# A change to a kernel

A Trainium2 kernel in raw Bass. Each change is traced through the code before it is run; then its result is given, and at the end why.

## The inputs

From the reference program:

~~~python
kernel_name = 'mk_conv_attn_hybrid_d4_conv_nhwc256_r4_d57b45'
~~~

The reference program's inputs, by name, type and shape:

~~~text
x: float32 [32, 16, 16, 64]
L0_conv_Wq: float32 [64, 64]
L0_conv_bq: float32 [64]
L0_conv_Wk: float32 [64, 64]
L0_conv_bk: float32 [64]
L0_conv_Wv: float32 [64, 64]
L0_conv_bv: float32 [64]
L0_conv_Wo: float32 [64, 64]
L0_conv_bo: float32 [64]
L0_conv_logit_scale: float32 [8, 1, 1]
L0_conv_cpb_w1: float32 [128, 2]
L0_conv_cpb_b1: float32 [128]
L0_conv_cpb_w2: float32 [8, 128]
L1_conv_Wr: float32 [64, 16]
L1_conv_br: float32 [16]
L1_conv_gamma: float32 [16]
L1_conv_beta: float32 [16]
L1_conv_mean: float32 [16]
L1_conv_var: float32 [16]
L1_conv_Ws: float32 [16, 144]
L1_conv_bs: float32 [144]
L1_conv_Wi: float32 [64, 64]
L1_conv_bi: float32 [64]
L2_attn_W_qkv: float32 [64, 192]
L2_attn_b_qkv: float32 [192]
L2_attn_W_out: float32 [64, 64]
L2_attn_b_out: float32 [64]
L2_ffn_Wr: float32 [64, 8]
L2_ffn_br: float32 [8]
L2_ffn_W1: float32 [8, 64, 128]
L2_ffn_b1: float32 [8, 128]
L2_ffn_W2: float32 [8, 128, 64]
L2_ffn_b2: float32 [8, 64]
L2_ffn_gamma: float32 [64]
L2_ffn_beta: float32 [64]
L3_attn_w_norm1: float32 [64]
L3_attn_w_qkv: float32 [64, 192]
L3_attn_w_out: float32 [64, 64]
L3_attn_b_out: float32 [64]
L3_attn_w_norm2: float32 [64]
L3_ffn_router_w: float32 [8, 64]
L3_ffn_w1: float32 [8, 682, 64]
L3_ffn_w2: float32 [8, 64, 682]
L3_ffn_w3: float32 [8, 682, 64]
~~~

## The kernel

This version passes the check below. Parts that the changes do not touch are left out, as marked.

~~~python
import concourse.bass as bass
from concourse import mybir
from contextlib import ExitStack
import numpy as np
F32, F16 = mybir.dt.float32, mybir.dt.float16
I32, U32 = mybir.dt.int32, mybir.dt.uint32
ALU = mybir.AluOpType
ACT = mybir.ActivationFunctionType
AX = mybir.AxisListType.X
B, HH, WW, C = 32, 16, 16, 64
HALF = B // 2
N = HH * WW
P = 2 * C
COLS = HALF * N
CHUNK = 512
NCH = COLS // CHUNK
# ... lines 17 to 27 left out
TILES = COLS // 128
# ... lines 29 to 47 left out
M = {n: i for i, n in enumerate(MATS)}
V = {n: i for i, n in enumerate(VECS)}
# ... lines 50 to 97 left out
TURN = {op: (name, i, len(ops)) for name, ops in CHUNKS.items() for i, op in enumerate(ops)}
def network(nc, xw_d, xi_d, mats_d, vecs_d, feats_d, cw1_d, wmask_d, taps_d, wexp_d,
            w1l2_d, w2l2_d, w1l3_d, w3l3_d, w2l3_d, out_d, slots_d, results_d):
    with ExitStack() as ctx:
# ... lines 102 to 104 left out
        def S(step):
            name = PLACE.get(step, (step, 0))[0]
            if name not in sems:
                sems[name] = nc.alloc_semaphore(name)
            return sems[name]
        def when(step, n):
            return S(step), PLACE.get(step, (step, 0))[1] + n
# ... lines 112 to 116 left out
        X = sb("X", [P, COLS])
        A = sb("A", [P, COLS])
        T1 = sb("T1", [P, COLS])
        T2X = sb("T2", [P, COLS + TILES * 2])
# ... lines 121 to 130 left out
        index = ctx.enter_context(nc.sbuf_tensor("index", [P, 2, 2 * TILES], U32))
# ... lines 132 to 238 left out
        def gn_scalar(act, t):
# ... lines 240 to 242 left out
            nc.scalar.activation(grs, gsd, ACT.Exp, scale=-0.5).then_inc(S(t + "_rs"), 1)
# ... lines 244 to 266 left out
        def ln_scalar(act, t, eps):
            act.preload_act_table_set("natural_log_exp_and_others")
            def rstd(c):
# ... lines 270 to 272 left out
                nc.scalar.activation(ch(T2, c), ch(T2, c), ACT.Exp, scale=-0.5).then_inc(S(t + "_rstd"), 1)
# ... lines 274 to 283 left out
        def rms_scalar(act, t, src, ready, eps):
# ... lines 285 to 287 left out
            for c in range(NCH):
# ... lines 289 to 291 left out
                nc.scalar.activation(ch(T2, c), ch(T2, c), ACT.Exp, scale=-0.5).then_inc(S(t + "_rstd"), 1)
# ... lines 293 to 378 left out
        gates5 = small[:, 0:128].rearrange("p (k n) -> p k n", k=2)
# ... lines 380 to 388 left out
        G5 = [t.rearrange("p (n c) -> p n c", c=C) for t in (A[:, :], X[:, :])]
        xtokn = T4.rearrange("p (n c) -> p n c", c=C)
# ... lines 391 to 406 left out
        def _(sp):
            sp.dma_start(T2[0:2, 0:TBL], feats_d).then_inc(S("loaded_feats"), 16)
            sp.dma_start(cw1, cw1_d).then_inc(S("loaded_feats"), 16)
            sp.dma_start(vecs[:, :], vecs_d).then_inc(S("loaded_vecs"), 16)
            sp.dma_start(mats[:, 0:EARLY, :], mats_d[:, 0:EARLY, :]).then_inc(S("loaded_early"), 16)
            for i in range(4):
                cut = slice(i * COLS // 4, (i + 1) * COLS // 4)
                sp.dma_start(T1[:, cut], xw_d[:, cut]).then_inc(S(f"loaded_xw_{i}"), 16)
            sp.dma_start(wmask, wmask_d).then_inc(S("loaded_wmask"), 16)
            sp.dma_start(mats[:, EARLY:, :], mats_d[:, EARLY:, :]).then_inc(S("loaded_mats"), 16)
            sp.dma_start(X[:, :], xi_d).then_inc(S("loaded_xi"), 16)
            sp.wait_ge(*when("l0_pv", PAIRS))
            sp.dma_start(taps, taps_d).then_inc(S("loaded_taps"), 16)
            sp.dma_start(wexp, wexp_d).then_inc(S("loaded_taps"), 16)
            sp.wait_ge(*when("loaded_taps", 32))
            sp.dma_start(w1l2, w1l2_d).then_inc(S("loaded_l2"), 16)
            sp.dma_start(w2l2, w2l2_d).then_inc(S("loaded_l2"), 16)
            sp.wait_ge(*when("loaded_l2", 32))
            sp.wait_ge(*when("l2_split", 4))
            sp.wait_ge(*when("tap_summed", NCH * KK))
            for i in range(2 * E):
                if i >= 2:
                    sp.wait_ge(*when("ups_split", 2 * (i - 1)))
                sp.dma_start(WS5[i % 2], (w1l3_d, w3l3_d)[i % 2][:, i // 2, :]).then_inc(S(f"loaded_l3_{i % 2}"), 16)
            sp.wait_ge(*when("y3_kept", HALF))
            for e in range(E):
                i = 2 * E + e
                sp.wait_ge(*when("ups_split", 2 * (i - 1)))
                sp.dma_start(WS5[i % 2][0:HB, 0:NHB * C], w2l3_d[:, e, :, :].rearrange("p k c -> p (k c)")) \
                    .then_inc(S(f"loaded_l3_{i % 2}"), 16)
            sp.wait_ge(*when("zeros5", 2))
            empty = zeros5.bitcast(F16).rearrange("p (e v) -> p e v", e=E)
            sp.dma_start(slots_d[E * CAP:E * CAP + EMPTY * SLOTS, :].rearrange("(t p i) v -> p t (i v)", p=P, i=SUB),
                         empty[:, 0:EMPTY, :]).then_inc(S("slots_empty"), 16)
            sp.wait_ge(*when("pads5", 1))
            for e in range(E):
                row = sp.value_load(pads5[0:1, e:e + 1], min_val=e * CAP, max_val=e * CAP + 2 * COLS)
                sp.dma_start(slots_d[bass.ds(row, SLOTS), :].rearrange("(p i) v -> p (i v)", i=SUB),
                             empty[:, e, :]).then_inc(S("slots_empty"), 16)
            sp.wait_ge(*when("slots_empty", 16 * (E + 1)))
            for k in range(2):
                for q in range(2):
                    sp.wait_ge(*when(f"sent_{k}_{q}", 16 * 4 * NCH))
            sp.wait_ge(*when("tiles5", 1))
            def load5(t, s):
                if later(t, 2):
                    sp.wait_ge(*when("turned5", t - 1))
                    sp.wait_ge(*when("ids5", t - 1))
                row = sp.value_load(rows5t[0:1, bass.ds(t, 1)], min_val=0, max_val=E * CAP + (EMPTY - 1) * SLOTS)
                sp.dma_start(XS[s], slots_d[bass.ds(row, SLOTS), :].rearrange("(p i) v -> p i v", i=SUB)) \
                    .then_inc(S(f"loaded_xs_{s}"), 16)
            for t in range(2):
                load5(t, t)
            for b in range(1, NT // ROUND):
                for r in range(2):
                    load5(b * 2 + r, r)
            load5(NT - 1, 0)
# ... lines 464 to 478 stand in the diff
        def _(pool):
            nc.gpsimd.memset(ident16[:, 128:136], 0.0).then_inc(S("ident16_pad"), 1)
            pool.wait_ge(*when("ident16", 1))
            pool.wait_ge(*when("ident16_pad", 1))
            for o in range(16):
                nc.gpsimd.tensor_copy(shifts[:, o, WT:2 * WT].rearrange("p (y x) -> p y x", x=WS),
                                      shifted(o)).then_inc(S("shifts_1"), 1)
            pool.wait_ge(*when("loaded_early", 16))
            nc.gpsimd.tensor_copy(wv16[:, 0, :], mat("wv0")).then_inc(S("wv_high"), 1)
            pool.wait_ge(*when("wv_high", 1))
            nc.gpsimd.tensor_tensor(wv16[:, 1, :], mat("wv0"), wv16[:, 0, :], ALU.subtract).then_inc(S("wv_low"), 1)
            pool.wait_ge(*when("g0_norm", HALF))
            for c in range(NCH):
                nc.gpsimd.tensor_copy(ch(A16[0], c), ch(A, c)).then_inc(S("a16_high"), 1)
                pool.wait_ge(*when("a16_high", c + 1))
                nc.gpsimd.tensor_tensor(ch(A16[1], c), ch(A, c), ch(A16[0], c), ALU.subtract) \
                    .then_inc(S("a16_low"), 1)
            part = PAIRS * HP * VW // 8
            for i in range(8):
                nc.gpsimd.memset(big[:, i * part:(i + 1) * part], 0.0).then_inc(S("vx_zero"), 1)
            pool.wait_ge(*when("loaded_wmask", 16))
            pool.wait_ge(*when("bias_sum", 4))
            for w in range(NWIN):
                nc.gpsimd.tensor_tensor(ch(T4, w).rearrange("p (h k) -> p h k", h=HEADS),
                                        ch(T4, 7).rearrange("p (h k) -> p h k", h=HEADS),
                                        wmask[:, w, :].unsqueeze(1).broadcast_to([P, HEADS, WT]),
                                        ALU.add).then_inc(S("bm_split"), 1)
                pool.wait_ge(*when("bm_split", 3 * w + 1))
                nc.gpsimd.tensor_copy(BM16[:, w, 0, :], ch(T4, w)).then_inc(S("bm_split"), 1)
                pool.wait_ge(*when("bm_split", 3 * w + 2))
                nc.gpsimd.tensor_tensor(BM16[:, w, 1, :], ch(T4, w), BM16[:, w, 0, :], ALU.subtract) \
                    .then_inc(S("bm_split"), 1)
            def stage_keys(k, w):
                n, s = at(k, 0), w % 2
                if n is None:
                    return
                pool.wait_ge(*when("q_norm", (NCH if not isinstance(n, int) else n // NWIN // 2 + 1)))
                pool.wait_ge(*when("k_norm", (NCH if not isinstance(n, int) else n // NWIN // 2 + 1)))
                reused(pool, "l0_scores", n)
                nc.gpsimd.tensor_tensor(QB[s].rearrange("p (h q) -> p h q", h=2),
                                        T1[:, bass.ds(n * WT, WT)].unsqueeze(1).broadcast_to([P, 2, WT]),
                                        vec("half0", 2).unsqueeze(2).broadcast_to([P, 2, WT]),
                                        ALU.mult).then_inc(S("l0_staged"), 1)
                nc.gpsimd.tensor_tensor(KX[s].rearrange("p (h k) -> p h k", h=HEADS),
                                        T2[:, bass.ds(n * WT, WT)].unsqueeze(1).broadcast_to([P, HEADS, WT]),
                                        hmask.unsqueeze(2).broadcast_to([P, HEADS, WT]),
                                        ALU.mult).then_inc(S("l0_staged"), 1)
            pool.wait_ge(*when("hmask", 1))
            steps(pool, stage_keys, 0)
            pool.wait_ge(*when("v_proj", PAIRS // 4))
            nc.gpsimd.memset(KVSf, 0.0).then_inc(S("kvs_zero"), 1)
            pool.wait_ge(*when("l0_pv", PAIRS))
            nc.gpsimd.memset(PAD[:, :, 0:PH:PH - 1, :], 0.0).then_inc(S("pad_zero"), 1)
            nc.gpsimd.memset(PAD[:, :, 1:1 + HH, 0:PH:PH - 1], 0.0).then_inc(S("pad_zero"), 1)
            pool.wait_ge(*when("loaded_taps", 32))
# ... lines 534 to 574 left out
                    pool.wait_ge(*when("down3", n - 3))
                nc.gpsimd.tensor_tensor(HID_LO[n % 4], HID[n % 4], HID_HI[n % 4], ALU.subtract).then_inc(S("low3"), 1)
            pool.wait_ge(*when("y3_kept", HALF))
            nc.gpsimd.memset(zeros5, 0.0).then_inc(S("zeros5"), 1)
            pool.wait_ge(*when("zeros5", 1))
            nc.gpsimd.tensor_copy(zeros5.bitcast(U32).rearrange("p (m v) -> p m v", v=RW // 2)[:, :, C],
                                  vec("dump0", 8 * SUB)).then_inc(S("zeros5"), 1)
            for i in range(2 * E, 3 * E):
                split5(i)
            def send5(c, k, q):
                if k == 1:
                    ns = slice(8 * c + 4 * q, 8 * c + 4 * q + 4)
                    pool.wait_ge(*when(f"sent_0_{q}", 16 * 4 * (c + 1)))
                    nc.gpsimd.tensor_copy(dest5[:, ns], later5[:, ns]).then_inc(S("dest5_later"), 1)
                    pool.wait_ge(*when("dest5_later", 2 * c + q + 1))
                for n in range(8 * c + 4 * q, 8 * c + 4 * q + 4):
                    pool.indirect_dma_start(
                        slots_d, bass.IndirectOffsetOnAxis(ap=index[:, k, n:n + 1], axis=0),
                        rows5[:, n * RW:(n + 1) * RW], None).then_inc(S(f"sent_{k}_{q}"), 16)
            pool.wait_ge(*when("dest5", 2))
            for c in range(NCH):
                pool.wait_ge(*chunk("rows5_low", c))
                pool.wait_ge(*chunk("index5_1", c))
                send5(c, 0, 0)
                send5(c, 0, 1)
                send5(c, 1, 0)
                send5(c, 1, 1)
            def ids5(t):
                if t >= 4:
                    pool.wait_ge(*when(f"resulted_{t % 2}", 16 * SUB * (t // 2 - 1)))
                pool.wait_ge(*when(f"loaded_xs_{t % 2}", 16 * (t // 2 + 1)))
                nc.gpsimd.tensor_copy(IDS[t % 4], XS[t % 2].bitcast(U32)[:, :, C]).then_inc(S("ids5"), 1)
            def results5(t, subs):
                pool.wait_ge(*when("y5", t + 1))
                pool.wait_ge(*when("ids5", t + 1))
                for i in subs:
                    pool.indirect_dma_start(
                        results_d, bass.IndirectOffsetOnAxis(ap=IDS[t % 4][:, i:i + 1], axis=0),
                        Y5[t % 2][:, i, :], None).then_inc(S(f"resulted_{t % 2}"), 16)
            ids5(0)
            ids5(1)
            def low5_pool(t, k):
                n = t * NHB + k
                pool.wait_ge(*when("high5", n + 1))
                if n >= 3:
                    pool.wait_ge(*when("down5", n - 2))
                nc.gpsimd.tensor_tensor(LO5[k % 3], H5[k % 3], HI5[k % 3], ALU.subtract).then_inc(S("low5_pool"), 1)
            for t in range(NT + 1):
                if t < NT:
                    low5_pool(t, 2)
                if t >= 1:
                    results5(t - 1, (0, 1))
                if t < NT:
                    low5_pool(t, 5)
                if t >= 1:
# ... lines 630 to 648 stand in the diff
            dve.wait_ge(*when("loaded_vecs", 16))
            nc.vector.tensor_tensor(hmask, mats[:, M["head"], 0:64:8], mats[:, M["head"], 64:128:8],
                                    ALU.add).then_inc(S("hmask"), 1)
            nc.vector.tensor_copy(ident16[:, 0:128], mat("ident")).then_inc(S("ident16"), 1)
            nc.vector.tensor_scalar(lsc, vec("ls0"), float(np.log(np.float32(100.0))), None, ALU.min) \
                .then_inc(S("lsc"), 1)
            dve.wait_ge(*when("ident16", 1))
            dve.wait_ge(*when("ident16_pad", 1))
            for o in range(16):
                nc.vector.tensor_copy(shifts[:, o, 0:WT].rearrange("p (y x) -> p y x", x=WS),
                                      shifted(o)).then_inc(S("shifts_0"), 1)
            def bias_entries():
                dve.wait_ge(*when("bias_exp", 1))
                nc.vector.tensor_scalar(zsig, zsig, 1.0, None, ALU.add).then_inc(S("bias_v"), 1)
                dve.wait_ge(*when("bias_v", 1))
                nc.vector.reciprocal(zsig, zsig).then_inc(S("bias_v"), 1)
                dve.wait_ge(*when("bias_v", 2))
                nc.vector.tensor_scalar(zsig, zsig, 16.0, None, ALU.mult).then_inc(S("bias_v"), 1)
                dve.wait_ge(*when("bias_v", 3))
                zs = zsig.rearrange("p (w h) -> p w h", h=HEADS)
                nc.vector.tensor_copy(z16[:, :, 0, :], zs).then_inc(S("bias_z16"), 1)
                dve.wait_ge(*when("bias_z16", 1))
                nc.vector.tensor_tensor(z16[:, :, 1, :], zs, z16[:, :, 0, :], ALU.subtract).then_inc(S("bias_z16"), 1)
            for b in range(HALF):
                if b == HALF // 4:
                    bias_entries()
                if b % 4 == 0:
                    dve.wait_ge(*when(f"loaded_xw_{b // 4}", 16))
                gn_image(dve, "g0", xw3, b)
            for b in range(HALF):
                gn_total(dve, "g0", b)
            gn_vector(dve, "g0", xw3)
            dve.wait_ge(*when("bias_rows", 1))
            for i in range(2):
                rows_ = bank[2 + i][:, :].rearrange("p (k v h) -> p v h k", v=2, h=HEADS)
                to = ch(T4, 7).rearrange("p (h k) -> p h k", h=HEADS)[:, :, 32 * i:32 * i + 32]
                nc.vector.tensor_copy(to, rows_[:, 0]).then_inc(S("bias_sum"), 1)
                dve.wait_ge(*when("bias_sum", 2 * i + 1))
                nc.vector.tensor_tensor(to, to, rows_[:, 1], ALU.add).then_inc(S("bias_sum"), 1)
            for t, T in (("q", T1), ("k", T2)):
                for c in range(NCH):
                    dve.wait_ge(*when(t + "_proj", c + 1))
                    nc.vector.tensor_scalar(ch(T, c), bank[c][:, :], vec(f"b{t}0"), None, ALU.add) \
                        .then_inc(S(t + "_biased"), 1)
                for c in range(NCH):
                    dve.wait_ge(*when(t + "_ssq", c + 1))
                    nc.vector.tensor_scalar(ch(T3, c), bank[c][:, :], 1e-24, 2.0 ** 20, ALU.max, ALU.mult) \
                        .then_inc(S(t + "_clip"), 1)
                if t == "q":
                    dve.wait_ge(*when("qscale", 1))
                for c in range(NCH):
                    dve.wait_ge(*when(t + "_rlen", c + 1))
                    nc.vector.scalar_tensor_tensor(ch(T, c), ch(T3, c), qscale if t == "q" else 1.0, ch(T, c),
                                                   ALU.mult, ALU.mult).then_inc(S(t + "_norm"), 1)
            dve.wait_ge(*when("vx_zero", 8))
            for j in range(2):
                nc.vector.tensor_copy(sum_cols.rearrange("p (h x d) -> p h x d", h=2, x=2)[:, :, j, :],
                                      vec(f"par{j}").unsqueeze(1).broadcast_to([P, 2, DH])) \
# ... lines 707 to 717 left out
            def shift_by_max(n):
# ... lines 719 to 726 left out
                nc.vector.tensor_tensor(sc, biased, rowmax[s].unsqueeze(2).broadcast_to([P, HEADS, WT]),
# ... lines 728 to 808 left out
            for c in range(NCH):
                dve.wait_ge(*when("k2_proj", c + 1))
                nc.vector.tensor_tensor(ch(T1, c).rearrange("p (j n) -> p j n", n=128),
                                        bank[c][:, :].rearrange("p (j n) -> p j n", n=128),
                                        rows[:, 0, :].unsqueeze(1).broadcast_to([P, 4, 128]), ALU.add) \
                    .then_inc(S("k2_biased"), 1)
            for c in range(NCH):
                dve.wait_ge(*when("v2_proj", c + 1))
                nc.vector.tensor_tensor(ch(T3, c).rearrange("p (j n) -> p j n", n=128),
                                        bank[c][:, :].rearrange("p (j n) -> p j n", n=128),
                                        rows[:, 1, :].unsqueeze(1).broadcast_to([P, 4, 128]), ALU.add) \
# ... lines 820 to 829 left out
            for c in range(NCH):
                k = ch(T1, c).rearrange("p (j n) -> p j n", n=64)
                nc.vector.tensor_tensor(k, k, kinv[:, 8 * c:8 * c + 8].unsqueeze(2).broadcast_to([P, 8, 64]),
# ... lines 833 to 838 left out
            for i in range(2):
                dve.wait_ge(*when("kv2", 8 * (i + 1)))
                for h in range(2):
                    q = slice(64 * h, 64 * h + 64)
                    nc.vector.tensor_tensor(KVS[q, 8 * i:8 * i + 8, q], bank[i][q, :].rearrange("p (b n) -> p b n", n=64),
                                            krs[q, 8 * i:8 * i + 8].unsqueeze(2).broadcast_to([64, 8, 64]), ALU.mult) \
# ... lines 845 to 873 left out
            def top2(p, n, probs, work, one1, one2, max1, max2, first):
                def spread(v):
                    return v.unsqueeze(2).broadcast_to([p, n, E])
                rank = vec("rank0", E)[0:p, :].unsqueeze(1).broadcast_to([p, n, E])
# ... lines 878 to 885 left out
            def softmax_vector(p, n, z, m, t):
                link(nc.vector.tensor_reduce(m, z, AX, ALU.max))
                nc.vector.tensor_tensor(z, z, m.unsqueeze(2).broadcast_to([p, n, E]), ALU.subtract) \
# ... lines 889 to 892 left out
                link(nc.vector.tensor_tensor(z, z, m.unsqueeze(2).broadcast_to([p, n, E]), ALU.mult))
# ... lines 894 to 903 left out
            link(nc.vector.tensor_tensor(lg3, lg3, ld[:, 8:16].unsqueeze(1).broadcast_to([HALF, 2, E]), ALU.mult))
# ... lines 905 to 912 left out
            for k, (one, g) in enumerate(((o13, s2a), (o23, s2b))):
                for h in range(2):
                    nc.vector.tensor_tensor(
                        odiag.rearrange("p (b h k e) -> p b h k e", h=2, k=2, e=E)[:, :, h, k, :],
                        eye.unsqueeze(2).broadcast_to([HALF, HALF, E]),
                        one[:, h, :].unsqueeze(1).broadcast_to([HALF, HALF, E]), ALU.mult).then_inc(S("r3_hot"), 1)
                nc.vector.tensor_tensor(kdiag.rearrange("p (b h k) -> p b h k", h=2, k=2)[:, :, :, k],
                                        eye.unsqueeze(2).broadcast_to([HALF, HALF, 2]),
                                        g.unsqueeze(1).broadcast_to([HALF, HALF, 2]), ALU.mult).then_inc(S("r3_hot"), 1)
            dve.wait_ge(*when("r3_hot", 6))
            link(nc.vector.tensor_tensor(o13, o13, s2a.unsqueeze(2).broadcast_to([HALF, 2, E]), ALU.mult))
            link(nc.vector.tensor_tensor(o23, o23, s2b.unsqueeze(2).broadcast_to([HALF, 2, E]), ALU.mult))
            link(nc.vector.tensor_tensor(o13, o13, o23, ALU.add))
            nc.vector.tensor_tensor(gdiag.rearrange("p (b g) -> p b g", g=16),
                                    mats[0:HALF, M["ident"], 0:HALF].unsqueeze(2).broadcast_to([HALF, HALF, 16]),
                                    o1.unsqueeze(1).broadcast_to([HALF, HALF, 16]), ALU.mult) \
# ... lines 929 to 931 left out
            for h in range(2):
                q = slice(64 * h, 64 * h + 64)
# ... lines 934 to 936 left out
            link(nc.vector.tensor_tensor(hotx3, hot3, vec("b1_0", E).unsqueeze(1).broadcast_to([P, 64, E]), ALU.mult))
            link(nc.vector.tensor_reduce(b1sel, hotx3, AX, ALU.add))
            link(nc.vector.tensor_tensor(hotx3[0:1], hot3[0:1],
                                         vec("rank0", E)[0:1, :].unsqueeze(1).broadcast_to([1, 64, E]), ALU.mult))
# ... lines 941 to 953 left out
            for h in range(2):
                q = slice(64 * h, 64 * h + 64)
                nc.vector.tensor_tensor(tb[q], g4[q, :, h, :],
                                        vec("b2_0", E)[q, :].unsqueeze(1).broadcast_to([64, HALF, E]), ALU.mult) \
# ... lines 958 to 991 left out
            nc.vector.tensor_copy(before16, mat("before")).then_inc(S("counting"), 1)
# ... lines 993 to 997 left out
            nc.vector.tensor_scalar(later5, dest5f, float(2 * P * TILES), None, ALU.add).then_inc(S("dest5"), 1)
# ... lines 999 to 1022 left out
            def ks4_spread(c):
# ... lines 1024 to 1026 left out
                nc.vector.tensor_tensor(KSR[c % 2], sums4(c)[:, :, 128:129].broadcast_to([P, 2, 128]),
                                        mat("head").unsqueeze(1).broadcast_to([P, 2, 128]), ALU.mult) \
                    .then_inc(S4("ks4_kept"), 1)
            def kv4_masked(c):
                nc.vector.tensor_tensor(KVR[c % 2], sums4(c)[:, :, 0:128],
                                        mat("head").unsqueeze(1).broadcast_to([P, 2, 128]), ALU.mult) \
# ... lines 1033 to 1051 left out
            def spread(v):
                return v.unsqueeze(2).broadcast_to([P, 8, E])
            rank5 = vec("rank0", E).unsqueeze(1).broadcast_to([P, 8, E])
# ... lines 1055 to 1083 left out
            def index5(c):
                old, new = base5[c % 2], base5[(c + 1) % 2]
                dve.wait_ge(*chunk("counted5", c))
                link(nc.vector.tensor_tensor(work5, bank[7][:, 0:64].rearrange("p (n e) -> p n e", e=E),
                                             old.unsqueeze(1).broadcast_to([P, 8, E]), ALU.add))
                nc.vector.tensor_tensor(new, old, bank[7][:, 64:64 + E], ALU.add).then_inc(S4("pos5"), 1)
                dve.wait_ge(*chunk("pos5", c))
                for k, one in enumerate((one5a, one5b)):
# ... lines 1092 to 1095 left out
            def gates_of(c):
                ga, gb = (gates5[:, k, 8 * c:8 * c + 8] for k in range(2))
# ... lines 1098 to 1134 left out
                    ks4_spread(k - 1)
                    q4_elu(k - 1)
                    kv4_masked(k - 1)
                if within(k):
                    n4_vector(k)
            total = base5[NCH % 2]
            nc.vector.tensor_copy(pads5, total[0:1, :]).then_inc(S("pads5"), 1)
            link(nc.vector.tensor_tensor(nt5, total, vec("cap0", E), ALU.subtract))
            link(nc.vector.tensor_scalar(nt5, nt5, 1.0 / SLOTS, (SLOTS - 1) / SLOTS - 0.5 + 0.5 / SLOTS,
                                         ALU.mult, ALU.add))
            link(nc.vector.tensor_scalar(nt5, nt5, 2.0 ** 23, None, ALU.add))
            link(nc.vector.tensor_scalar(nt5, nt5, -2.0 ** 23, None, ALU.add))
            src, dst = nt5, end5
            for d in (1, 2, 4):
                link(nc.vector.tensor_copy(dst[:, 0:d], src[:, 0:d]))
                link(nc.vector.tensor_tensor(dst[:, d:], src[:, d:], src[:, 0:E - d], ALU.add))
                src, dst = dst, (end5b if dst is end5 else end5)
            ends = src
            link(nc.vector.tensor_scalar(delta5, nt5, -float(SLOTS), float(CAP), ALU.mult, ALU.add))
            tiles = mats[0:1, M["iota"], 0:2 * NB]
            link(nc.vector.tensor_tensor(cmp5, tiles.unsqueeze(2).broadcast_to([1, 2 * NB, E]),
                                         ends[0:1, :].unsqueeze(1).broadcast_to([1, 2 * NB, E]), ALU.is_ge))
            link(nc.vector.tensor_reduce(exp5, cmp5, AX, ALU.add))
            link(nc.vector.tensor_tensor(sum5t, cmp5, delta5[0:1, :].unsqueeze(1).broadcast_to([1, 2 * NB, E]), ALU.mult))
            link(nc.vector.tensor_reduce(rows5f, sum5t, AX, ALU.add))
            link(nc.vector.scalar_tensor_tensor(rows5f, tiles, float(SLOTS), rows5f, ALU.mult, ALU.add))
            nc.vector.tensor_copy(rows5t, rows5f).then_inc(S("tiles5"), 1)
            link(nc.vector.tensor_scalar(exp5, exp5, float(E - 1), None, ALU.min))
            digits = exp5.rearrange("p (b r) -> p b r", r=ROUND)
            link(nc.vector.tensor_copy(pack5, digits[:, :, ROUND - 1]))
            for r in range(ROUND - 2, -1, -1):
                link(nc.vector.scalar_tensor_tensor(pack5, pack5, float(E), digits[:, :, r], ALU.mult, ALU.add))
            link(nc.vector.tensor_scalar(pack5, pack5, float(E), None, ALU.mult))
            link(nc.vector.tensor_tensor(pack5[:, 1:], pack5[:, 1:], digits[:, 0:NB - 1, ROUND - 1], ALU.add))
            nc.vector.tensor_copy(expert[:, :], pack5).then_inc(S("expert5"), 1)
            def tile_vector(b, s):
                t = 2 * b + s
                for k in range(NHB):
                    n, q = t * NHB + k, k % 3
                    dve.wait_ge(*when("silu5", n + 1))
                    if later(n, 3):
                        dve.wait_ge(*(low_made(t, k - 3) if k >= 3 else low_made(t - 1, k + 3)))
                    nc.vector.tensor_tensor(H5[q], bank[3 + q][0:HB, :], S5[q], ALU.mult).then_inc(S("hid5"), 1)
                    if later(n, 1) and (k - 1) % NHB in DVE_LOW:
                        low5(n - 1, (k - 1) % 3)
                    if k == 2 and later(t, 1):
                        sum5(t - 1, (s - 1) % 2)
            def low5(n, q):
                dve.wait_ge(*when("high5", n + 1))
                if later(n, 3):
                    dve.wait_ge(*when("down5", n - 2))
                nc.vector.tensor_tensor(LO5[q], H5[q], HI5[q], ALU.subtract).then_inc(S("low5"), 1)
            def sum5(t, s):
                dve.wait_ge(*when("y5_high", t + 1))
                y = bank[6 + s][:, :].rearrange("p (i v c) -> p i v c", v=2, c=C)
# ... lines 1190 to 1208 stand in the diff
            act.wait_ge(*when("loaded_vecs", 16))
            act.wait_ge(*when("bias_hid", 1))
            nc.scalar.activation(zhid, bank[1][:, 0:TBL], ACT.Relu, bias=vec("cb1")).then_inc(S("bias_relu"), 1)
            act.wait_ge(*when("bias_z", 1))
            nc.scalar.activation(zsig, bank[1][:, 256:256 + 8 * HEADS], ACT.Exp, scale=-1.0) \
                .then_inc(S("bias_exp"), 1)
            act.wait_ge(*when("lsc", 1))
            nc.scalar.activation(qscale, lsc, ACT.Exp).then_inc(S("qscale"), 1)
            gn_scalar(act, "g0")
            for t, T in (("q", T1), ("k", T2)):
                for c in range(NCH):
                    act.wait_ge(*when(t + "_biased", c + 1))
                    if t == "k":
                        act.wait_ge(*when("q_norm", c + 1))
                    nc.scalar.activation(ch(T3, c), ch(T, c), ACT.Square).then_inc(S(t + "_sq"), 1)
                for c in range(NCH):
                    act.wait_ge(*when(t + "_clip", c + 1))
                    nc.scalar.activation(ch(T3, c), ch(T3, c), ACT.Ln).then_inc(S(t + "_len"), 1)
                    act.wait_ge(*when(t + "_len", c + 1))
                    nc.scalar.activation(ch(T3, c), ch(T3, c), ACT.Exp, scale=-0.5, bias=vec("ln10")) \
                        .then_inc(S(t + "_rlen"), 1)
            def exp_scores(n):
                act.wait_ge(*when("l0_shifted", n + 1))
                if n >= 2:
                    act.wait_ge(*when("l0_turned", n - 1))
                nc.scalar.activation(PR[n % 2], SC[n % 2], ACT.Exp).then_inc(S("l0_exp"), 1)
            def keep_turned(n):
                act.wait_ge(*when("l0_turned", n + 1))
                if n >= 2:
                    act.wait_ge(*when("l0_pv", n - 1))
                nc.scalar.activation(PT[n % 2], bank[2 + n % 2][:, :], ACT.Copy).then_inc(S("l0_pt"), 1)
            def invert_sums(m):
                act.wait_ge(*when("l0_pv", GROUP * (m + 1)))
                if m >= 2:
                    act.wait_ge(*when("l0_out", m - 1))
                nc.scalar.activation(RS[m % 2], bank[6 + m % 2][:, :], ACT.Ln).then_inc(S("l0_lnsum"), 1)
                act.wait_ge(*when("l0_lnsum", m + 1))
                nc.scalar.activation(RS[m % 2], RS[m % 2], ACT.Exp, scale=-1.0).then_inc(S("l0_rsum"), 1)
            def add_bias(c):
                nc.scalar.activation(ch(X, c), ch(X, c), ACT.Identity, bias=wo_bias).then_inc(S("xi_biased"), 1)
            act.wait_ge(*when("k_norm", NCH))
            act.wait_ge(*when("v_ready", PAIRS // 2))
            act.wait_ge(*when("l0_bo", 1))
            act.wait_ge(*when("loaded_xi", 16))
            for k in range(PAIRS + 3):
                if k < PAIRS:
                    exp_scores(k)
                if 1 <= k <= PAIRS:
                    keep_turned(k - 1)
                if k % GROUP == 2 and k >= 6:
                    invert_sums(k // GROUP - 1)
                if k % 8 == 4 and k < PAIRS:
                    add_bias(k // 8)
            gn_scalar(act, "g1")
            nc.scalar.activation(bnv[:, 1:2], vec("va1"), ACT.Ln, bias=vec("eps3")).then_inc(S("bn_sd"), 1)
            act.wait_ge(*when("bn_sd", 1))
            nc.scalar.activation(bnv[:, 2:3], bnv[:, 1:2], ACT.Exp, scale=-0.5).then_inc(S("bn_rs"), 1)
            act.wait_ge(*when("bn_v", 3))
            for c in range(NCH):
                act.wait_ge(*when("r_proj", c + 1))
                nc.scalar.activation(ch(T1, c), bank[c][:, :], ACT.Relu, bias=bnv[:, 5:6], scale=bnv[:, 3:4]) \
# ... lines 1270 to 1276 left out
            for n in range(NCH * NSPLIT):
# ... lines 1278 to 1280 left out
                nc.scalar.activation(PROD_HI[n % 3], PROD[n % 3], ACT.Copy).then_inc(S("tap_high"), 1)
# ... lines 1282 to 1291 left out
            nc.scalar.activation(krs, kln, ACT.Exp, scale=-0.5, bias=vec("ln16")).then_inc(S("k2_rs"), 1)
# ... lines 1293 to 1295 left out
            def q_rs(c):
# ... lines 1297 to 1299 left out
                nc.scalar.activation(ch(T1, c), ch(T1, c), ACT.Exp, scale=-0.5, bias=vec("ln20")) \
                    .then_inc(S("q2_rs"), 1)
            for c in range(NCH):
# ... lines 1303 to 1307 left out
                nc.scalar.activation(ch(T1, c), bank[c % 4][:, :], ACT.Square, scale=1e-12 * 2.0 ** 20,
# ... lines 1309 to 1317 left out
            for c in range(NCH):
                nc.scalar.activation(ch(X16[0], c), ch(A, c), ACT.Copy).then_inc(S("x16_high"), 1)
            def half_inputs(n):
                act.wait_ge(*when("xs2_sel", n + 1))
                nc.scalar.activation(ch(XS2[n % 2], n // 2), bank[4 + n % 4][:, :], ACT.Copy).then_inc(S("xs2"), 1)
# ... lines 1323 to 1350 left out
            def rooted(op, ready, c):
                act.wait_ge(*chunk(ready, c))
                nc.scalar.activation(T2P[c], T2P[c], ACT.Exp, scale=-0.5).then_inc(S4(op), 1)
# ... lines 1354 to 1356 left out
            def v4_kept(c):
# ... lines 1358 to 1362 left out
                nc.scalar.activation(VR[c % 2][:, :, 0:128], bank[3][:, :].rearrange("p (j n) -> p j n", n=128),
                                     ACT.Copy).then_inc(S4("v4_kept"), 1)
# ... lines 1365 to 1367 left out
            def z4_scalar(c):
# ... lines 1369 to 1371 left out
                nc.scalar.activation(ch(T3, c), ch(T3, c), ACT.Exp, scale=-1.0).then_inc(S4("z4"), 1)
# ... lines 1373 to 1375 left out
            def x_kept(c):
                act.wait_ge(*chunk("x_turned", c))
                nc.scalar.activation(ch(T4, c), bank[7][:, :], ACT.Copy).then_inc(S4("xtok"), 1)
            def high5_rows(c):
                act.wait_ge(*chunk("a_turned", c))
                nc.scalar.activation(rows5v[:, 8 * c:8 * c + 8, 0:C], bank[6][:, :].rearrange("p (n c) -> p n c", c=C),
                                     ACT.Copy).then_inc(S4("rows5_high"), 1)
# ... lines 1383 to 1398 left out
                    k4_exp(k - 1)
                if within(k - 3):
                    r5_exp(k - 3)
                if within(k - 2):
                    squared("m4_sq", "h4", k - 2, ch(T4, k - 2))
                if within(k - 3):
                    x_kept(k - 3)
                if within(k - 1):
                    v4_kept(k - 1)
                if within(k):
                    squared("n4_sq", "a4", k, ch(A, k))
                if within(k - 3):
                    high5_rows(k - 3)
                if within(k - 2):
                    logged("m4_ln", "m4_ms", k - 2, bank[5][:, :], "eps6")
                    rooted("m4_rstd", "m4_ln", k - 2)
                if within(k):
                    logged("n4_ln", "n4_ms", k, bank[1][:, :], "eps6")
                    rooted("n4_rstd", "n4_ln", k)
                if within(k - 1):
                    q4_exp(k - 1)
            def turned_x(t, s):
                act.wait_ge(*when("turned5", t + 1))
                nc.scalar.activation(XT[s], bank[6 + s][:, :], ACT.Copy).then_inc(S("xt5"), 1)
            def high5(n, q):
                act.wait_ge(*when("hid5", n + 1))
                if later(n, 3):
                    act.wait_ge(*when("down5", n - 2))
                nc.scalar.activation(HI5[q], H5[q], ACT.Copy).then_inc(S("high5"), 1)
            def result5(t, s, b):
                act.wait_ge(*when("down5", NHB * t + NHB))
                if later(t, 2):
                    act.wait_ge(*when(f"resulted_{s}", 16 * SUB * b))
                y = bank[6 + s][:, :].rearrange("p (i v c) -> p i v c", v=2, c=C)
                nc.scalar.activation(Y5[s], y[:, :, 0, :], ACT.Copy).then_inc(S("y5_high"), 1)
            def tile_scalar(b, s, final=False):
                t = 2 * b + s
                for k in range(NHB):
                    n, q = t * NHB + k, k % 3
                    act.wait_ge(*when("up5", n + 1))
                    if later(n, 3):
                        act.wait_ge(*when("hid5", n - 2))
                    nc.scalar.activation(S5[q], bank[q][0:HB, :], ACT.Silu).then_inc(S("silu5"), 1)
                    if later(n, 1):
                        high5(n - 1, (k - 1) % 3)
                    if k == 2 and later(t, 1):
                        result5(t - 1, (s - 1) % 2, b - 1 if s == 0 else b)
                    if k == 4 and not final:
                        turned_x(t + 1, (s + 1) % 2)
            turned_x(0, 0)
            for t in range(2):
                tile_scalar(0, t)
            for b in range(1, NT // ROUND):
                for r in range(2):
                    tile_scalar(b, r)
# ... lines 1454 to 1459 stand in the diff
            pe.wait_ge(*when("loaded_feats", 32))
            nc.tensor.matmul(bank[1][:, 0:TBL], cw1, T2[0:2, 0:TBL], start=True, stop=True).then_inc(S("bias_hid"), 1)
            pe.wait_ge(*when("bias_relu", 1))
            for i in range(8):
                mm = nc.tensor.matmul(bank[1][:, 256 + HEADS * i:256 + HEADS * (i + 1)], zhid[:, 16 * i:16 * i + 128],
                                      vec("w2c0", HEADS), start=True, stop=True)
            mm.then_inc(S("bias_z"), 1)
            pe.wait_ge(*when("loaded_early", 16))
            pe.wait_ge(*when("shifts_0", 16))
            pe.wait_ge(*when("shifts_1", 16))
            pe.wait_ge(*when("bias_z16", 2))
            for key in range(WT):
                entry = (WS - 1) * (2 * WS) - (key // WS * (2 * WS - 1) + key % WS)
                mm = nc.tensor.matmul(bank[2 + key // 32][:, key % 32 * 16:key % 32 * 16 + 16],
                                      shifts[:, entry % 16, :],
                                      z16[:, entry // 16, :, :].rearrange("p v h -> p (v h)"), start=True, stop=True)
            mm.then_inc(S("bias_rows"), 1)
            gn_tensor(pe, "g0")
            for t in ("q", "k"):
                for c in range(NCH):
                    if t == "q":
                        pe.wait_ge(*when("g0_norm", 2 * (c + 1)))
                        if c == 0:
                            pe.wait_ge(*when("g0_grpc", 1))
                        if c in (2, 3):
                            pe.wait_ge(*when("bias_sum", 2 * (c - 1)))
                    else:
                        pe.wait_ge(*when("q_clip", c + 1))
                    nc.tensor.matmul(bank[c][:, :], mat(f"w{t}0"), ch(A, c), start=True, stop=True) \
                        .then_inc(S(t + "_proj"), 1)
                for c in range(NCH):
                    pe.wait_ge(*when(t + "_sq", c + 1))
                    nc.tensor.matmul(bank[c][:, :], mat("head"), ch(T3, c), start=True, stop=True) \
                        .then_inc(S(t + "_ssq"), 1)
            pe.wait_ge(*when("wv_low", 1))
            pe.wait_ge(*when("a16_low", NCH))
            for g in range(PAIRS // 4):
                if g < NCH:
                    pe.wait_ge(*when("k_clip", g + 1))
                else:
                    pe.wait_ge(*when("v_ready", 2 * (g - NCH + 1)))
                for i in range(4):
                    n = 4 * g + i
                    for x in range(2):
                        for a, v in ((0, 0), (0, 1), (1, 0)):
                            mm = nc.tensor.matmul(
                                bank[g % NCH][64 * x:64 * x + 64, i * 64:(i + 1) * 64], A16[a][:, n * WT:(n + 1) * WT],
                                wv16[:, v, :].rearrange("p (g x d) -> p g x d", x=2, d=DH)[:, :, x, :],
                                start=(a + v == 0), stop=(a == 1))
                mm.then_inc(S("v_proj"), 1)
            def scores(n):
                s = n % 2
                pe.wait_ge(*when("l0_staged", (n + 1) * 2))
                if n >= 2:
                    pe.wait_ge(*when("l0_shifted", n - 1))
# ... lines 1515 to 1527 left out
            def weigh(n):
                m, cols = n // GROUP, slice(n % GROUP * 128, (n % GROUP + 1) * 128)
# ... lines 1530 to 1604 left out
            for i, (left, right) in enumerate(((mat("wq2t"), mat("centre")), (mat("wk2t"), mat("centre")),
# ... lines 1606 to 1631 left out
            for b in range(HALF):
                pe.wait_ge(*when("k2_ready", b // 2 + 1))
                for j in range(2):
                    for h in range(2):
                        part = slice((2 * b + j) * 128 + 64 * h, (2 * b + j) * 128 + 64 * h + 64)
# ... lines 1637 to 1826 left out
            def counted5(c):
# ... lines 1828 to 1832 left out
                for n in range(8):
                    mm = nc.tensor.matmul(bank[7][:, 8 * n + 8:72].rearrange("p (n e) -> p n e", e=E), ones16,
                                          sel16[:, 8 * n:8 * n + 8].unsqueeze(1).broadcast_to([P, 8 - n, E]),
# ... lines 1836 to 1885 left out
            def down5(n, t, k, s, e):
# ... lines 1887 to 1889 left out
                for v, H in enumerate((LO5[q], HI5[q])):
# ... lines 1891 to 1937 left out
def constants():
# ... lines 1939 to 1962 left out
    for hs in (slice(0, -ws), slice(-ws, -SS), slice(-SS, None)):
        for wsl in (slice(0, -ws), slice(-ws, -SS), slice(-SS, None)):
# ... lines 1965 to 1979 left out
def kernel(x, **w):
# ... lines 1981 to 2030 left out
    for e in range(E):
        vecs[f"w2c{e}"] = w["L0_conv_cpb_w2"][e]
        for m in range(SUB):
            vecs[f"dump{e * SUB + m}"] = 2 * P * 2 * TILES + e * SLOTS + SUB * np.arange(128) + m
# ... lines 2035 to 2070 left out
    args.append(nc.dram_tensor("results", (2 * P * 2 * TILES + 8 * SLOTS, C), F32, kind="Internal").ap())
# ... lines 2072 to 2074 left out
    return y.reshape(128, TILES, 2, C).transpose(2, 1, 0, 3).reshape(B, HH, WW, C)
~~~

## The check

Each version is built for the chip and then run in the instruction-level simulator with its race detector on. The run must end, and the outputs must be finite and agree with the reference within bounds. A version can fail by a data race, a semaphore race, a deadlock, NaN or inf, wrong values, a read of memory that it has not written, or a refusal by the build. The simulator fills memory that was never written with NaN and refuses most reads of bytes that still belong to an earlier tile. The race detector takes semaphore waits and drains, with what follows from them, as order. Queue order serves between TensorE's matmuls and transposes, except in the row-tile case below; on another engine it does not order a compute instruction's write after an earlier compute instruction's read, whatever the distance. It also counts as data races, when nothing orders them, two engines on one PSUM bank and 32-partition quadrant, reads included; two matmuls from different row tiles of one tiling mode into one bank and quadrant; and two Pool instructions in which different Q7 cores both read or both write the same 16 partitions, the cores being counted from each operand's start partition. A wait on an engine's compute instruction covers its earlier compute instructions. Most reads of SBUF or PSUM bytes last written under another tensor's name are refused, padding included.

## Change 1, to the kernel above

~~~diff
--- before.py
+++ after.py
@@ -464,15 +464,12 @@
             for s in range(2):
                 sp.wait_ge(*when(f"resulted_{s}", 16 * SUB * ((NT + 1 - s) // 2)))
             back = results_d[0:2 * P * 2 * TILES, :].rearrange("(k p n) c -> k p n c", k=2, p=P)
-            for i in range(4):
-                ns = slice(16 * i, 16 * i + 16)
-                for k in range(2):
-                    sp.dma_start(G5[k][:, ns, :], back[k][:, ns, :]).then_inc(S(f"back_{i}"), 16)
-            for c in range(NCH):
-                if c in (1, 3, 5):
-                    sp.wait_ge(*when("mixed5_pool", c // 2 + 1))
-                else:
-                    sp.wait_ge(*when("mixed5", {0: 1, 2: 2, 4: 3, 6: 4, 7: 5}[c]))
+            for c in range(NCH):
+                ns = slice(8 * c, 8 * c + 8)
+                for k in (1, 0):
+                    sp.dma_start(G5[k][:, ns, :], back[k][:, ns, :]).then_inc(S(f"back_{k}_{c % 4}"), 16)
+            for c in range(NCH):
+                sp.wait_ge(*when("mixed5", c + 1))
                 sp.dma_start(out_d[:, c * CHUNK:(c + 1) * CHUNK], ch(T4, c)).then_inc(S("stored"), 16)
             sp.wait_ge(*when("stored", 16 * NCH))
         @block.gpsimd
@@ -630,19 +627,6 @@
                     results5(t - 1, (2, 3))
                     if t + 1 < NT:
                         ids5(t + 1)
-            for c in (1, 3, 5):
-                pool.wait_ge(*when(f"back_{c // 2}", 32))
-                ns = slice(8 * c, 8 * c + 8)
-                for k in range(2):
-                    g = G5[k][:, ns, :]
-                    nc.gpsimd.tensor_tensor(g, g, gates5[:, k, ns].unsqueeze(2).broadcast_to([P, 8, C]), ALU.mult) \
-                        .then_inc(S("mix5_pool"), 1)
-                pool.wait_ge(*when("mix5_pool", 3 * (c // 2) + 2))
-                nc.gpsimd.tensor_tensor(G5[0][:, ns, :], G5[0][:, ns, :], G5[1][:, ns, :], ALU.add) \
-                    .then_inc(S("mix5_pool"), 1)
-                pool.wait_ge(*when("mix5_pool", 3 * (c // 2) + 3))
-                nc.gpsimd.tensor_tensor(xtokn[:, ns, :], xtokn[:, ns, :], G5[0][:, ns, :], ALU.add) \
-                    .then_inc(S("mixed5_pool"), 1)
         @block.vector
         def _(dve):
             dve.wait_ge(*when("loaded_early", 16))
@@ -1190,19 +1174,17 @@
                 nc.vector.tensor_tensor(Y5[s], Y5[s], y[:, :, 1, :], ALU.add).then_inc(S("y5"), 1)
             steps3(dve, tile_vector)
             sum5(NT - 1, (NT - 1) % 2)
-            for i, c in enumerate((0, 2, 4, 6, 7)):
-                dve.wait_ge(*when(f"back_{c // 2}", 32))
+            for c in range(NCH):
+                dve.wait_ge(*when(f"back_0_{c % 4}", 16 * (c // 4 + 1)))
                 ns = slice(8 * c, 8 * c + 8)
-                for k in range(2):
-                    g = G5[k][:, ns, :]
-                    nc.vector.tensor_tensor(g, g, gates5[:, k, ns].unsqueeze(2).broadcast_to([P, 8, C]), ALU.mult) \
-                        .then_inc(S("mix5"), 1)
-                dve.wait_ge(*when("mix5", 3 * i + 2))
-                nc.vector.tensor_tensor(G5[0][:, ns, :], G5[0][:, ns, :], G5[1][:, ns, :], ALU.add) \
+                g = G5[0][:, ns, :]
+                nc.vector.tensor_tensor(g, g, gates5[:, 0, ns].unsqueeze(2).broadcast_to([P, 8, C]), ALU.mult) \
                     .then_inc(S("mix5"), 1)
-                dve.wait_ge(*when("mix5", 3 * i + 3))
-                nc.vector.tensor_tensor(xtokn[:, ns, :], xtokn[:, ns, :], G5[0][:, ns, :], ALU.add) \
-                    .then_inc(S("mixed5"), 1)
+                dve.wait_ge(*when("mix5", 2 * c + 1))
+                nc.vector.tensor_tensor(g, g, xtokn[:, ns, :], ALU.add).then_inc(S("mix5"), 1)
+                dve.wait_ge(*when("mix5", 2 * c + 2))
+                dve.wait_ge(*when("weighed5", 8 * c + 8))
+                nc.vector.tensor_tensor(xtokn[:, ns, :], g, G5[1][:, ns, :], ALU.add).then_inc(S("mixed5"), 1)
         @block.scalar
         def _(act):
             act.preload_act_table_set("natural_log_exp_and_others")
@@ -1454,6 +1436,11 @@
             tile_scalar(NT // ROUND, 0, final=True)
             high5(NT * NHB - 1, (NHB - 1) % 3)
             result5(NT - 1, (NT - 1) % 2, (NT - 1) // 2)
+            for n in range(2 * TILES):
+                if n % 8 == 0:
+                    act.wait_ge(*when(f"back_1_{n // 8 % 4}", 16 * (n // 32 + 1)))
+                nc.scalar.activation(G5[1][:, n, :], G5[1][:, n, :], ACT.Copy, scale=gates5[:, 1, n:n + 1]) \
+                    .then_inc(S("weighed5"), 1)
         @block.tensor
         def _(pe):
             pe.wait_ge(*when("loaded_vecs", 16))
~~~

### Trace

1. The hunks in order.
 - SP, read-back: four DMA pairs on `back_0..3` become eight pairs of 8 columns, `k` in (1, 0), on `back_{k}_{c % 4}`. They write `G5[1]` (X) and `G5[0]` (A) from `results_d`.
 - SP, stores: each store now waits on `mixed5` for `c + 1`; `mixed5_pool` disappears.
 - Pool: the mixing block for c = 1, 3, 5 goes, with `mix5_pool` and `mixed5_pool`.
 - DVE: mixes all eight chunks in three instructions each, on `mix5` (2 per chunk) and `mixed5` (1 per chunk), and waits on `back_0_*` and `weighed5`.
 - ACT: 64 new Copy activations scale `G5[1]` in place by `gates5[:, 1, n:n + 1]`, on `weighed5`, after waits on `back_1_*`.

2. Shapes. B = 32, so HALF = 16, N = 256, COLS = 4096, TILES = 32. `G5[k]` is [128, 64, 64]. Chunk c takes n from 8c to 8c + 7, which is 512 columns, so `ch(T4, c)` and `xtokn[:, ns, :]` are the same columns. For c = 7, ns is 56 to 63, the end of the tensor. The DMA sides are both [128, 8, 64]. These close.

3. DMA increments by name. SP issues c = 0: `back_1_0`, `back_0_0`; c = 1: `back_1_1`, `back_0_1`; c = 3: `back_1_3`, `back_0_3`; c = 4: `back_1_0` and `back_0_0` again; c = 7: `back_1_3` and `back_0_3` again. Each of the eight names gets two DMAs, 32 in all. Between c = 0 and c = 4 the SP loop holds no wait at all: its body is only `sp.dma_start(G5[k][:, ns, :], back[k][:, ns, :]).then_inc(...)`. Thus up to sixteen DMAs are in flight, two on each semaphore.

4. DVE side of those names. c = 0 waits `back_0_0` for 16; c = 3 waits `back_0_3` for 16; c = 4 waits `back_0_0` for 32; c = 7 waits `back_0_3` for 32. The waits for 32 need everything and are exact. Can the wait for 16 be met by something other than the DMA of chunk 0? A DMA's 16 arrive as separate +1s from up to 16 engines. Slowest dims are 128 partitions on the SBUF side and 128 on the DRAM side, so sixteen engines take part. If engines 0 to 7 finish both chunk 0 and chunk 4 while engines 8 to 15 have finished neither, the count is 16 and half of chunk 0 has not landed. The Trainium skill's DMA page describes just this for two in-flight DMAs sharing one semaphore, and asks for one semaphore per in-flight slot.

5. Could some order on the SP queue rescue it? The same page says completion is not FIFO per issuing engine, so issuing c = 0 earlier proves nothing about its completion. Does any consumer wait hold back the DMA of c = 4? SP's only waits near are `resulted_{s}` before the loop and `mixed5` after it. Neither lies between. The suspicion therefore stands: the wait for 16 on `back_0_0` can be met by increments of two different DMAs.

6. ACT side. n = 0 waits `back_1_0` for 16, n = 8 `back_1_1` for 16, n = 24 `back_1_3` for 16, n = 32 `back_1_0` for 32, n = 56 `back_1_3` for 32. The index is right: n // 8 is the chunk and n // 32 is c // 4. The first four waits have the same fault as step 4, since c and c + 4 share a name with nothing in between. This is eight ambiguous waits in total.

7. Does the removed form share the property? There, `back_{i}` took two DMAs and its consumers waited for 32, the sum of both, so no mixture could meet it early. The other reused DMA semaphores shown also either wait for the total, as `loaded_l2` at 32 and `slots_empty` at 16 * (E + 1), or hold the next DMA behind the consumer, as `loaded_xs_{s}` behind `turned5` and `ids5`. The new scheme does neither.

8. `PLACE` is left out. A step mapped there gets a shared semaphore with a base count. Whether the new names appear there cannot be seen; unmapped, each gets its own semaphore. By name count, `back` goes from 4 to 8, two pool names go, `weighed5` comes: three more. The total cannot be formed.

9. ACT operand legality. `ACT.Copy` in place on [128, 64] of X with a [128, 1] scale. `G5` comes from `X[:, :]`, `gates5` from `small[:, 0:128]`. The skill's ScalarE page allows a per-partition pointer for scale. In-place reading and writing is one instruction, and the 64 instructions touch disjoint columns. The gates' writer is in left-out lines of `gates_of`; ACT's wait follows SP's wait on `pads5`, which DVE increments after its chunk steps, so the order is carried by SP where those gates are written there. This closes to that extent.

10. DVE trip c = 0: the multiply makes `mix5` 1, the wait for 1 passes; the add `g = g + xtokn` makes 2; waits for 2 and for `weighed5` 8; the last add writes `xtokn`, `mixed5` 1. Trip c = 3: waits for 7 and 8, `weighed5` 32. Trip c = 7: 15 and 16, `weighed5` 64, `mixed5` 8. The overwrite of `xtokn` follows its read through `mix5` 2c + 2. The sum is gate0*A + x + gate1*X, the same three terms as before.

11. Deadlock? ACT needs only `back_1_*` and its own earlier work; DVE needs `back_0_*` and `weighed5`; SP stores need `mixed5` 1 to 8, which DVE gives. Pool ends after its last `results5`, and SP waits for both `resulted_{s}` before the read-back. No cycle appears. The stores read `ch(T4, c)` after `mixed5` c + 1, which orders them.

12. Weighing. All values, shapes and the DVE chain close. The fault in steps 4 to 6 is in the program on every schedule: two unordered DMAs increment one semaphore and a wait for 16 sits among them. The data read after that wait is consequently unordered as well, but the ambiguous wait is the root and should be named first. The forecast is a semaphore race on a `back_{k}_{c % 4}` wait, at ACT's or DVE's first chunk.

Verdict before the run: it fails with a semaphore race (chance of passing: 9 in 100).

### Result

The version failed with a semaphore race.

~~~text
SemaphoreRace: SP (I-870) increments semaphore 133:back_1_0 from 16 to 32 and is not ordered after Activation (I-9879)'s wait for it >= 16, which can be met by SP (I-862) (incremented it to 16) and also by this update: on hardware the wait may pass after either.
~~~

## Trying a fix

Step 6, with step 4's arithmetic, found it: Activation's I-9879 waits on `back_1_0` for 16, which SP's I-862 (c = 0) and I-870 (c = 4) can both feed. All eight names need it mended: pairing neighbouring chunks and waiting for 32 counts every increment without new semaphores or SP waits.

~~~diff
--- before.py
+++ after.py
@@ -468,5 +468,5 @@
                 ns = slice(8 * c, 8 * c + 8)
                 for k in (1, 0):
-                    sp.dma_start(G5[k][:, ns, :], back[k][:, ns, :]).then_inc(S(f"back_{k}_{c % 4}"), 16)
+                    sp.dma_start(G5[k][:, ns, :], back[k][:, ns, :]).then_inc(S(f"back_{k}_{c // 2}"), 16)
             for c in range(NCH):
                 sp.wait_ge(*when("mixed5", c + 1))
@@ -1176,5 +1176,5 @@
             sum5(NT - 1, (NT - 1) % 2)
             for c in range(NCH):
-                dve.wait_ge(*when(f"back_0_{c % 4}", 16 * (c // 4 + 1)))
+                dve.wait_ge(*when(f"back_0_{c // 2}", 32))
                 ns = slice(8 * c, 8 * c + 8)
                 g = G5[0][:, ns, :]
@@ -1438,6 +1438,6 @@
             result5(NT - 1, (NT - 1) % 2, (NT - 1) // 2)
             for n in range(2 * TILES):
-                if n % 8 == 0:
-                    act.wait_ge(*when(f"back_1_{n // 8 % 4}", 16 * (n // 32 + 1)))
+                if n % 16 == 0:
+                    act.wait_ge(*when(f"back_1_{n // 16}", 32))
                 nc.scalar.activation(G5[1][:, n, :], G5[1][:, n, :], ACT.Copy, scale=gates5[:, 1, n:n + 1]) \
                     .then_inc(S("weighed5"), 1)
~~~

Each of the eight names still gets two DMAs, now of chunks 2i and 2i + 1, and every wait asks for 32, their sum. No increment can replace another. The name count is unchanged, and SP issues all sixteen DMAs without needing a consumer, so no deadlock arises. ACT's waits at n = 0, 16, 32, 48 cover all 64 columns. What remains is a left-out `PLACE` entry or a data fault hidden so far; neither seems likely. Chance of passing: 90 in 100.

The patched version passed the check.

The run confirms that eight names, two DMAs each, with every wait at 32, pass the check; the patched version was not run on a chip. The patch cures the fault: each wait asks for the total of its name. It gives up some overlap, since an even chunk's first use now also waits for the next chunk's load. The DVE and ACT hunks were not tested apart, and no other printed place needs the same repair. The "64 columns" in the text before the run are 64 blocks of 64 columns, one activation each.

## Why change 1 failed

The race detector's rule decides it: for a wait for at least a count, an increment that the wait did not count is safe when it is ordered after the wait, or after the increments that were counted. The second DMA on each name was ordered after neither. Before the change, waits for the total left no increment uncounted. A chip could be harmed too: the Trainium skill's DMA page reports stale reads on trn2 in this arrangement. This kernel on a chip is not run.

The trace in hindsight. Steps 3 to 5 decided it: eight names with two DMAs each, no wait on SP between c = 0 and c = 4, and a consumer's wait for 16 on each name. Step 6 named the very semaphore of the message.

Recounted: sixteen DMAs, eight names, eight ambiguous waits (four on DVE, four on ACT); `mix5` ends at 16 and `weighed5` at 64.

Step 1's "8 columns" is loose: each DMA moves 8 blocks of 64, the 512 columns of step 2.

Step 7's two kinds do not cover every reused DMA semaphore shown. Pool's `ids5(4)` waits on `resulted_0` for 64 after `results5(2, ...)` has already issued more DMAs on it. Those are not held behind that wait. They are safe because they follow `y5` for tile 2, which follows ACT's own wait for the same 64, so they are ordered after the counted increments.

Step 8 rested on the left-out `PLACE`; the message prints `back_1_0` under its own name, so that name is not mapped there. Step 9's order for the gates rested partly on left-out lines of `gates_of`. The patched version keeps the activations and the DVE chain and passed, which bears out steps 9 to 11 for the simulator only.

To carry over. When a read-back is split into more DMAs over rotated semaphore names, check each wait that does not ask for the total of the DMAs in flight on its name: every DMA it does not count must be ordered either after that wait or after the completion of the DMAs it does count.
